# A change to a kernel

A Trainium2 kernel in raw Bass. Each change is traced through the code before it is run; then its result is given, and at the end why.

## The inputs

From the reference program:

~~~python
kernel_name = 'mk_adaln_attn_ffn_d1_seqx_r2_ef2d9a'
~~~

The reference program's inputs, by name, type and shape:

~~~text
x: float32 [2, 2048, 512]
itok_B_0_63: int32 [2]
itok_B_0_8: int32 [2]
L0_cond_W: float32 [64, 512, 512]
L0_cond_b: float32 [64, 512]
L0_attn_w_qkv: float32 [1536, 512]
L0_attn_w_out: float32 [512, 512]
L0_attn_alibi_slopes: float32 [16]
L0_cond2_W1: float32 [10, 512, 128]
L0_cond2_b1: float32 [10, 128]
L0_cond2_W2: float32 [10, 128, 512]
L0_cond2_b2: float32 [10, 512]
L0_cond2_gamma: float32 [10, 512]
L0_cond2_beta: float32 [10, 512]
L0_ffn_weight_int8: int8 [512, 512]
L0_ffn_weight_scale: float32 [512, 1]
L0_ffn_bias: float32 [512]
~~~

## The kernel

This version passes the check below. Parts that the changes do not touch are left out, as marked.

~~~python
from contextlib import ExitStack
import numpy as np
import concourse.bass as bass
from concourse import mybir
ALU = mybir.AluOpType
ACT = mybir.ActivationFunctionType
AX = mybir.AxisListType
F32 = mybir.dt.float32
F32R = mybir.dt.float32r
BF16 = mybir.dt.bfloat16
I32 = mybir.dt.int32
RMAX = bass.bass_isa.ReduceOp.max
P = 128
HG = 4
CH = 512
TT = CH // P
SLOTS = 2
BANKS = 2
EVAC = 2
NORMED = 3
ON_ACT = ("rt", "a", "zt")
STAGED = 3
YRING = 4
GRING = 8
NUM_LAG = 2
LAG = 6
# ... lines 27 to 29 left out
NORM = 6
# ... lines 31 to 36 left out
class Piece:
    def __init__(self, head, kb, q0, width, bank, at):
        self.head, self.kb, self.q0, self.width, self.bank, self.at = head, kb, q0, width, bank, at
class Job:
    def __init__(self, name, parts, after=(), start=0, end=0, lag=EVAC):
        self.name, self.parts, self.after, self.start, self.end, self.lag = name, parts, after, start, end, lag
        self.at = None
        self.index = None
        self.needs = None
def number(jobs):
    i = 0
    for job in jobs:
        if job.parts:
            job.index = i
            i += 1
        job.needs = max([a.index + 1 for a in job.after if a.parts], default=None)
    return jobs
# ... lines 54 to 56 left out
def after_jobs(j, start=0, end=0, late=0, evac=EVAC, normed=NORMED):
    o = Job(("o", j), [0.86] * 4, (), start, end)
    rt = Job(("rt", j), [0.45], (o,), start, late, evac)
    b2 = Job(("b2", j), [], (rt,), start, late, 0)
    a = Job(("a", j), [0.86], (rt,), start, late, evac)
    w2 = Job(("w2", j), [0.86], (a, b2), start, late, evac)
    norm = Job(("norm", j), [], (w2,), start, late, 0)
    zt = Job(("zt", j), [0.45], (norm,), start, late, normed)
    return [o, rt, b2, a, w2, norm, zt]
def woven(jobs_of, tiles, n=2):
    return number([job for j in tiles[::n] for step in zip(*[jobs_of(j + i) for i in range(n)]) for job in step])
def ranks(items):
    n, r = {"dve": 0, "act": 0, "norm": 0}, []
    for job in items:
        eng = "act" if job.name[0] in ON_ACT else "norm" if job.name[0] == "n" else "dve"
        n[eng] += 1
# ... lines 73 to 79 stand in the diff
            self.units.append([len(self.pairs) + i for i in range(len(pairs))])
            self.pairs += pairs
            self.chunk += [c] * len(pairs)
        def both(c, *blocks):
            return [[Piece(2 * p + i, kb, q0, CH - q0, i, sum(CH - q for _, q in blocks[:n]))
                     for i in range(2) for n, (kb, q0) in enumerate(blocks)] for p in range(HG // 2)]
        for c in range(n_chunks):
            self.first.append(len(self.pairs))
            self.first_unit.append(len(self.units))
            for kb in range(TT * c):
                unit(c, *both(c, (kb, 0)))
            d = TT * c
# ... lines 92 to 96 left out
        self.unit_of = [u for u, pairs in enumerate(self.units) for _ in pairs]
        self.has_next = has_next
        made = {}
        for job in others:
            if job.name[0] == "h" and opens:
                made.setdefault(job.name[1] // TT, []).append(job)
        f, end = self.first, len(self.pairs) - 1
        over = [f[3] + 2 * TT * (c + 1) for c in range(2)]
        wanted = [(("q", 1), 0, 0), (("k", 1), 0, 8), (("v", 1), 0, 13)] if opens else []
        wanted += [(("q", 2), f[1] + 1, f[2] - 5), (("k", 2), f[1] + 2, f[2] + 8), (("v", 2), f[1] + 3, f[2] + 10),
                   (("q", 3), f[2] + 1, f[3] - 5), (("k", 3), f[2] + 2, f[3] - 3), (("v", 3), f[2] + 3, f[3])]
        if has_next:
            wanted += [(("q", 0, "next"), f[3] + 1, f[3] + 16), (("k", 0, "next"), over[0] + 1, end - 8),
                       (("v", 0, "next"), over[0] + LAG, end - 6), (("k", 1, "next"), over[1] + 1, end - 4),
                       (("v", 1, "next"), over[1] + LAG, end - 2), (("q", 1, "next"), end - 4, end)]
        projections, staged = [], None
        for name, start, until in wanted:
            after = (made.get(name[1], []) if len(name) == 2 else []) + ([staged] if name[0] != "v" and staged else [])
            projections.append(Job(name, [0.86] * 4, after, start, until, EVAC if name[0] == "v" or not staged else STAGED))
            if name[0] != "v":
                staged = projections[-1]
        norms = [] if opens else [Job(("n", n_chunks - 1, "prev"), [0.86], (), LAG - 1 + NORM, LAG + NORM)]
        norms += [Job(("n", c), [0.86], (), self.last[c] + LAG + NORM, self.last[c] + LAG + NORM + 1) for c in range(n_chunks - 1)]
# ... lines 120 to 127 stand in the diff
        for u, pairs in enumerate(self.units):
            k = pairs[-1] + LAG
            product_at[k % n_pairs] = u - n_units * (k // n_pairs)
        self.late = sorted(u for u in product_at.values() if u < 0)
        for k in range(n_pairs):
            self.events.append(("qk", k))
            left = max(-1.0, min(left, 0.5)) + 0.9 + slack
            while True:
                if current is None:
                    ready = [t for t in tracks if t and t[0].start <= k and
                             all(a.at is not None and (a.at + t[0].lag <= k or t[0].end <= k) for a in t[0].after)]
# ... lines 139 to 144 left out
                    if not tight and t[0].parts and t[0].end > k and len(full) == BANKS and full[0].at + 2 > k:
# ... lines 146 to 153 left out
                if part == len(current.parts):
                    self.events.append(("item" if current.parts else "step", current))
# ... lines 156 to 159 left out
        assert not any(tracks) and current is None
        number(order)
# ... lines 162 to 164 left out
    def item(self, *name):
        return [job.name for job in self.items].index(name)
def adaln_attn_ffn(nc, x, ids_cond, ids_lang, cond_w, cond_b, w_qkv, w_out, slopes, W1, b1, W2, b2,
                   gamma, beta, w8, w8_scale, bias, out):
    B, T, C = x.shape
    NH = slopes.shape[0]
    D = C // NH
    A = W1.shape[2]
    KC = C // P
    NG = NH // HG
    NC = T // CH
    KB = T // P
    assert D * HG == P and NG == KC and A == P and NC == 4 and B == 2
    SCALE = float(np.float32(1.0) / np.sqrt(np.float32(D)))
    plain = Group(NC, [], True)
    first = plain.first + [len(plain.pairs)]
    UNITS, PAIRS = len(plain.units), len(plain.pairs)
    opening = Group(NC, [job for j in range(TT, KB)
                         for job in cond_jobs(j, first[j // TT - 1], first[j // TT] - (12 if j >= 2 * TT else 5))], True, True, 1.5)
    def made_early(tiles, until):
        return [job for j in tiles for job in cond_jobs(j, 4, until)]
    spare_a = Group(NC, made_early(range(0, 6), PAIRS - 4), True, slack=0.5)
    spare_b = Group(NC, made_early(range(6, 12), PAIRS - 4), True, slack=0.5)
    closing = Group(NC, made_early(range(12, KB), first[3] - 1), True, slack=0.5)
    def done_late(tiles, start):
        return [job for j in tiles for job in after_jobs(j, start, PAIRS - 4, PAIRS - 2)]
    joining = Group(NC, done_late(range(0, 5), 8), True, slack=0.7)
# ... lines 192 to 202 stand in the diff
    NPROJ = 3 * HG + 1
    def runs(b):
        return list(enumerate((opening, spare_a, spare_b, closing) if b == 0 else (joining, late_a, late_b, ending)))
    def batch_of(g, name):
        return (0 if g is opening else 1) if name[0] in ("xt", "h") else (1 if g is ending else 0)
    starts, n = {}, (PRO, PRO, 0)
    for b in range(B):
        for hg, g in runs(b):
            starts[b, hg] = n
            n = tuple(v + w for v, w in zip(n, (len(g.items), g.evacs["dve"], g.evacs["act"])))
    REST, REST_DVE, REST_ACT = n
    PRO_JOBS = woven(cond_jobs, range(TT))
    columns = [after_jobs(j) for j in range(DONE, KB)]
    END_JOBS = number([column[s - i] for s in range(len(columns[0]) + TT) for i, column in reversed(list(enumerate(columns)))
# ... lines 217 to 227 stand in the diff
                body(b, hg, b * NG + hg, g, starts[b, hg])
    with ExitStack() as ctx:
        def sb(name, shape, dt=F32):
            return ctx.enter_context(nc.sbuf_tensor(name, shape, dt))
        def sem(name):
            return ctx.enter_context(nc.semaphore(name))
        hT = sb("hT", [P, KC, T])
        kst = sb("kst", [P, HG, T], F32R)
        qmv = sb("qmv", [P, 2, HG, CH], F32R)
        stage = sb("stage", [P, 2, CH], F32R)
        vv = sb("vv", [P, KB, P])
        wT = sb("wT", [P, 3, KC, P])
        oT = sb("oT", [P, NG, T])
        yb = sb("yb", [P, YRING, 2 * CH])
# ... lines 242 to 245 left out
        area = sb("area", [P, 23 * 256])
# ... lines 247 to 256 left out
        stats = sb("stats", [P, PLACES, 6])
        mv = sb("mv", [P, PLACES, 2])
        vare = sb("vare", [P, PLACES])
        half = sb("half", [P, PLACES])
        rstd = sb("rstd", [P, PLACES])
        shift = sb("shift", [P, PLACES])
        amax = sb("amax", [P, B * KB])
# ... lines 264 to 267 left out
        it = ctx.enter_context(nc.psum_tensor("it", [P, BANKS, CH], F32))
        ov = ctx.enter_context(nc.psum_tensor("ov", [P, CH], F32))
        dn = ctx.enter_context(nc.psum_tensor("dn", [P, CH], F32))
        qal = nc.dram_tensor("qal", [NH, 4, T], F32, kind="Internal").ap()
        kal = nc.dram_tensor("kal", [NH, 4, T], F32, kind="Internal").ap()
# ... lines 273 to 292 left out
        s_res = [sem(f"s_res_{i}") for i in range(PLACES)]
# ... lines 294 to 298 left out
        s_item = sem("s_item")
        s_evac = sem("s_evac")
        s_evac_act = sem("s_evac_act")
# ... lines 302 to 309 left out
        s_num = sem("s_num")
        s_pv = sem("s_pv")
# ... lines 312 to 316 left out
        s_b2 = [sem(f"s_b2_{i}") for i in range(PLACES)]
        s_u = [sem(f"s_u_{i}") for i in range(PLACES)]
        s_rstd = [sem(f"s_rstd_{i}") for i in range(PLACES)]
        s_zst = [sem(f"s_zst_{i}") for i in range(PLACES)]
        s_xst = [sem(f"s_xst_{i}") for i in range(PLACES)]
# ... lines 322 to 330 left out
        s_piece = sem("s_piece")
# ... lines 332 to 340 left out
        def views(*sizes):
            at, r = 0, []
            for n in sizes:
                r.append(area[:, at:at + n])
                at += n
            return r
        wc, xin, xT = views(KC * C, 2 * C, KC * 2 * P)
        woT, w1, w2, b2row, res, resT, hid = views(KC * C, KC * A, C, C, 2 * C, KC * 2 * P, 2 * P)
        wc, woT, w1 = (v.rearrange("p (k m) -> p k m", k=KC) for v in (wc, woT, w1))
        xin, res = (v.rearrange("p (t c) -> p t c", t=2) for v in (xin, res))
        xT, resT = (v.rearrange("p (t k n) -> p t k n", t=2, k=KC) for v in (xT, resT))
        hid = hid.rearrange("p (t n) -> p t n", t=2)
        hst = area[:, 8 * C:10 * C].rearrange("p (t k n) -> p t k n", t=2, k=KC)
# ... lines 354 to 364 stand in the diff
        w8_raw = hT[:, :, CH:CH + 2 * C].bitcast(I32)
        woT_s = gb[:, 0:2, :].rearrange("p a n -> p (a n)").rearrange("p (m c) -> p m c", m=KC)
        wqT_s = gb[:, 2:8, :].rearrange("p a n -> p (a n)").rearrange("p (g s k n) -> p g s k n", g=NG, s=3, k=KC)
        w8T_s = area[:, 2 * KC * C:2 * KC * C + KC * C // 2].bitcast(BF16).rearrange("p (m c) -> p m c", m=KC)
# ... lines 369 to 371 left out
        w8T = wT[:, :, :, :].rearrange("p s k n -> p (s k n)").bitcast(BF16)[:, 0:KC * C].rearrange("p (m c) -> p m c", m=KC)
        wsrow = vv[:, 0:4, :].rearrange("p t n -> p (t n)")
        spread = vv[:, 4, :]
        brow = wT[:, :, :, :].rearrange("p s k n -> p (s k n)")[:, KC * C // 2:KC * C // 2 + C]
        tmp = area[:, 0:4 * C].rearrange("p (a c) -> p a c", a=4)
        block = ctx.enter_context(nc.Block())
        x_t = x.rearrange("b (j p) d -> b j p d", p=P)
        out_t = out.rearrange("b (c t p) d -> b c p t d", p=P, t=TT)
        wq_t = w_qkv.rearrange("(s m p) c -> p s m c", s=3, p=P)
        def final(m):
            if m < KB:
# ... lines 383 to 390 stand in the diff
            return (s_bb, ON_POOL.index(m) + 1) if m in ON_POOL else (s_bd, ON_DVE.index(m) + 1)
        brow_k = brow.rearrange("p (k n) -> p k n", k=KC)
        def tmp_k(m):
            return tmp[:, m % 4, :].rearrange("p (k n) -> p k n", k=KC)
        def yview(n):
            return yb[:, n % YRING, :].rearrange("p (h n) -> p h n", h=2)
        def gview(n):
            return gb[:, n % GRING, :].rearrange("p (h n) -> p h n", h=2)
        def products_until(n):
            return n // PAIRS * UNITS + plain.unit_of[n % PAIRS] + 1
        def lagging(g, carry, lag):
            at = {}
            for c in range(NC):
                k = g.last[c] + LAG + lag
# ... lines 405 to 410 left out
        def ops_before(g, G):
            return 2 if g is opening else 2 * NC * G + 4
        def zs_before(b, j):
            order = [job.name[1] for g in ((ending,) if b == B - 1 else LATE) for job in g.items if job.name[0] == "zt"]
            n = KB * b
            return n + (order.index(j - 2) + 1 if j >= 2 else 0)
        @block.sync
        def _(sp):
            def load_x(b, j):
                sp.dma_start(xin[:, j % 2], x_t[b, j]).then_inc(s_x[j % 2], 16)
            def load_res(b, j):
                a, _ = place(b, j)
                sp.dma_start(res[a], x_t[b, j]).then_inc(s_res[a], 16)
            def operand(which, c, hg):
                dst, al = (qmv[:, c % 2].bitcast(F32), qal) if which == 0 else (kst[:, :, c * CH:(c + 1) * CH].bitcast(F32), kal)
                for h in range(HG):
                    src = [stage[h * D:(h + 1) * D, part, :].bitcast(F32) for part in range(2)]
                    for group, part in ((1, 0), (2, which), (3, 1 - which)):
                        sp.dma_start(dst[group * D:(group + 1) * D, h, :], src[part]).then_inc(s_op, 16)
                sp.dma_start(dst[0:4], al[bass.ds(hg * HG, HG), :, c * CH:(c + 1) * CH]
                             .rearrange("h r n -> r h n")).then_inc(s_op, 16)
            def load_made(c):
                chunk = slice(c * CH, (c + 1) * CH)
                sp.dma_start(hT[:, :, chunk], h_d[:, :, chunk]).then_inc(s_hl, 16)
            def keep_outputs(c):
                sp.wait_ge(s_norm, (NG - 1) * NC + c + 1)
                chunk = slice(c * CH, (c + 1) * CH)
                sp.dma_start(o_d[:, :, chunk], oT[:, :, chunk]).then_inc(s_ost, 16)
            def load_outputs(j):
                sp.wait_ge(s_ost, 16 * max(3, j // TT + 1))
# ... lines 441 to 445 left out
            def after_weights(lid):
                def bw(dst, src):
                    sp.dma_start(dst, src).then_inc(s_bw, 16)
# ... lines 449 to 472 left out
            for i, job in enumerate(PRO_JOBS):
                if job.name[0] == "xt":
                    sp.wait_ge(s_item, i + 1)
                    load_x(0, job.name[1] + 2)
            sp.wait_ge(s_evac, 2 * TT + 3 * KC)
# ... lines 478 to 481 left out
            sp.wait_ge(s_evac, 2 * TT + 3 * KC + 1)
            operand(0, 0, 0)
            sp.wait_ge(s_evac, PRO)
# ... lines 485 to 499 left out
            def after(b, job, i, done):
                what, j = job.name
                a, _ = place(b, j)
                tok = slice(j * P, (j + 1) * P)
                if what == "o":
                    if b == 0 and j + 2 < KB:
# ... lines 506 to 517 stand in the diff
                    sp.dma_start((hT if b == B - 1 else z_d)[:, :, tok], resT[a]).then_inc(s_zst[a], 16)
            def group(b, hg, G, g, bases):
                base, dve_base, act_base = bases
                carry = g is not opening
                regroups, backs = lagging(g, carry, REGROUP), lagging(g, carry, ROWS)
                item, k = 0, 0
                if g in (joining, ending):
                    d = b if g is ending else b - 1
                    sp.wait_ge(s_evac, dve_base)
                    after_weights(lids[d])
                    for j in range(2):
                        load_res(d, j)
                    if g is joining:
                        for j in range(2):
                            load_outputs(j)
                if g is spare_a:
                    sp.wait_ge(s_evac, dve_base)
# ... lines 535 to 537 left out
                if g is closing:
                    sp.wait_ge(s_evac, dve_base)
# ... lines 540 to 543 left out
                    made_at = max(g.item("v", 3), g.item("h", KB - 1))
                for e in g.events:
# ... lines 546 to 551 left out
                    if e[0] != "item":
                        continue
                    what, c = e[1].name[0:2]
                    rank = g.ranks[item][1]
                    if what in ("q", "k"):
                        sp.wait_ge(s_evac, dve_base + rank)
                        nhg = hg if len(e[1].name) == 2 else (0 if g is closing else hg + 1)
# ... lines 559 to 568 stand in the diff
                    elif what == "v" and c == NC - 1 and g.has_next:
                        sp.wait_ge(s_item, base + item + 1)
                        nhg = 0 if g is closing else hg + 1
                        sp.dma_start(wT[:, :, :, :], wT_d[bass.ds(nhg, 1)].rearrange("a p s k n -> (a p) s k n")
                                     if not isinstance(nhg, int) else wT_d[nhg]).then_inc(s_wt, 16)
                    elif what == "xt" and c + 2 < KB:
                        sp.wait_ge(s_item, base + item + 1)
                        load_x(batch_of(g, e[1].name), c + 2)
                    elif what == "h" and g is not opening:
                        sp.wait_ge(s_evac, dve_base + rank)
                        sp.dma_start(h_d[:, :, c * P:(c + 1) * P], hst[:, c % 2]).then_inc(s_hst[c % 2], 16)
                    elif what == "n" and (g is joining if len(e[1].name) == 3 else g is closing):
                        keep_outputs(c)
                    elif what in ("o", "zt"):
                        after(batch_of(g, e[1].name), e[1], base + item, (act_base if what == "zt" else dve_base) + rank)
                    if g is closing and item == made_at:
# ... lines 585 to 587 left out
                    item += 1
            for_groups(group)
            def load_sums(i):
                tiles = slice(SUMS[i], SUMS[i + 1])
                sp.dma_start(ring_g[:, tiles.start * C:tiles.stop * C].rearrange("p (j c) -> p j c", c=C),
                             x1_d[tiles].rearrange("j p c -> p j c")).then_inc(s_x1[i], 16)
            projected = max(i for i, job in enumerate(ending.items) if job.name[0] in ("q", "k", "v"))
            sp.wait_ge(s_item, starts[B - 1, NG - 1][0] + projected + 1)
            sp.dma_start(brow, bias.rearrange("(a n) -> a n", a=1).to_broadcast([P, C])).then_inc(s_br, 16)
# ... lines 597 to 605 stand in the diff
            for c in range(NC):
                tok = slice(c * CH, (c + 1) * CH)
                sp.dma_start(z0[:, :, tok], z_d[:, :, tok]).then_inc(s_e0[c], 16)
            for job, (eng, rank) in zip(END_ITEMS, END_RANKS):
                after(B - 1, job, REST + job.index, (REST_ACT if eng == "act" else REST_DVE) + rank)
            for m in range(B * KB):
                n, t = m // TT, m % TT
# ... lines 613 to 618 left out
            sp.wait_ge(s_st, 16 * B * KB)
        @block.gpsimd
        def _(pool):
            pool.memset(ident[:, :], 0.0).then_inc(s_const, 1)
            pool.wait_ge(s_const, 1)
            pool.affine_select(out=ident[:, :], in_=ident[:, :], compare_op=ALU.not_equal, fill=1.0, base=0,
                               pattern=[[-1, P]], channel_multiplier=1).then_inc(s_const, 1)
            pool.iota(idx, pattern=[[1, T]], base=0, channel_multiplier=0).then_inc(s_const, 1)
# ... lines 627 to 630 left out
            pool.affine_select(out=unseen[:, :], in_=unseen[:, :], compare_op=ALU.is_ge, fill=UNSEEN, base=0,
# ... lines 632 to 638 left out
            pool.affine_select(out=heads[:, :], in_=heads[:, :], compare_op=ALU.is_ge, fill=0.0, base=0,
                               pattern=[[1, P]], channel_multiplier=-D).then_inc(s_const, 1)
            pool.wait_ge(s_const, 11)
            pool.affine_select(out=heads[:, :], in_=heads[:, :], compare_op=ALU.is_ge, fill=0.0, base=D - 1,
# ... lines 643 to 645 left out
            pool.memset(kst[0:32, :, :].bitcast(F32), 0.0).then_inc(s_zero, 1)
            def after(b, job, base):
                what, j = job.name
                a, m = place(b, j)
# ... lines 650 to 657 stand in the diff
                    pool.wait_ge(s_rstd[a], 2 * m + 1)
                    pool.tensor_scalar(shift[:, a:a + 1], mv[:, a, 0:1], rstd[:, a:a + 1], -1.0,
                                       ALU.mult, ALU.mult).then_inc(s_rstd[a], 1)
                    pool.wait_ge(s_rstd[a], 2 * m + 2)
                    pool.tensor_scalar(res[a], res[a], rstd[:, a:a + 1], shift[:, a:a + 1],
                                       ALU.mult, ALU.add).then_inc(s_u[a], 1)
            def group(b, hg, G, g, bases):
                base = bases[0]
# ... lines 666 to 671 left out
                for e in g.events:
                    if e[0] in ("qk", "pv") and k is not None:
# ... lines 674 to 677 left out
                    elif e[0] == "step":
                        after(batch_of(g, e[1].name), e[1], base)
                if k is not None:
                    scored(k)
            for_groups(group)
            def biased(m):
                if m >= KB:
# ... lines 685 to 692 stand in the diff
            del sums[:2 * TT]
            for job in END_JOBS:
                if not job.parts:
                    after(B - 1, job, REST)
                    if job.name[0] == "b2":
                        biased(sums.pop(0))
            for m in sums:
                biased(m)
            for m in range(1, B * KB, 2):
                pool.wait_ge(s_o1, m + 1)
                pool.wait_ge(*biased_by(m))
                pool.tensor_tensor(final(m), final(m), tmp_k(m), ALU.add).then_inc(s_ap, 1)
        @block.scalar
        def _(act):
# ... lines 707 to 709 left out
            def after(b, job, item, z_before):
                what, j = job.name
                a, m = place(b, j)
                bank = it[:, item % BANKS] if item < REST else end_bank(item)
                feat = bank.rearrange("p (k n) -> p k n", k=KC)
                act.wait_ge(s_item, item + 1)
                if what == "rt":
                    if m:
                        act.wait_ge(s_zst[a], 16 * m)
                        act.wait_ge(s_amax, z_before)
                    act.activation(resT[a], feat, ACT.Copy).then_inc(s_evac_act, 1)
                elif what == "a":
                    act.wait_ge(s_bw, 16 * 7 * (b + 1))
                    act.activation(hid[a], bank[:, 0:P], ACT.Relu, bias=b1c[:, 0:1]).then_inc(s_evac_act, 1)
                elif what == "zt":
                    for k in range(KC):
                        r = act.activation(resT[a][:, k, :], feat[:, k], ACT.Identity, scale=gam[:, k:k + 1],
                                           bias=bet[:, k:k + 1])
                    r.then_inc(s_evac_act, 1)
            def group(b, hg, G, g, bases):
                after_pair = {}
                k = 0
                for e in g.events:
                    if e[0] == "qk":
                        k = e[1]
                    elif e[0] == "item" and e[1].name[0] in ON_ACT:
                        after_pair.setdefault(k, []).append(e[1])
                for k in range(PAIRS):
                    n = G * PAIRS + k
                    if n >= YRING:
                        act.wait_ge(s_num, n - YRING + 1)
# ... lines 741 to 747 left out
                        d = batch_of(g, job.name)
                        after(d, job, bases[0] + job.index, zs_before(d, job.name[1]))
            act.wait_ge(s_chain, 9)
            act.wait_ge(s_wst, 48)
# ... lines 752 to 757 stand in the diff
            act.wait_ge(s_amr, 3)
# ... lines 759 to 771 stand in the diff
                act.wait_ge(s_q1, n + 1)
                if n >= 4:
                    act.wait_ge(s_mm8, TT * (n - 3))
                act.activation(zq[:, n % 4], zr, ACT.Identity, bias=-MAGIC).then_inc(s_q2, 1)
        @block.tensor
        def _(pe):
            pe.wait_ge(s_const, 2)
            def emptied(i, of, dve_base, act_base, norm_base=0, before=None):
                if i < 0 and before is None:
                    pe.wait_ge(s_evac, dve_base + i + 1)
                elif i < 0:
                    emptied(len(before.items) + i, before.ranks, dve_base - before.evacs["dve"], act_base - before.evacs["act"],
                            norm_base - before.evacs["norm"])
                elif of[i][0] == "dve":
                    pe.wait_ge(s_evac, dve_base + of[i][1])
                elif of[i][0] == "norm":
                    pe.wait_ge(s_norm, norm_base + of[i][1])
                else:
                    pe.wait_ge(s_evac_act, act_base + of[i][1])
            def straight(i):
                if i >= BANKS:
                    pe.wait_ge(s_evac, i - BANKS + 1)
                return it[:, i % BANKS]
            def transposes(dst, srcs):
                for i, s in enumerate(srcs):
                    r = pe.transpose(dst[:, i * P:(i + 1) * P], s, ident[:, :])
                return r
            def compute(bank, job, part, b, G, of, dve_base, act_base, norm_base=0, wT=wT):
                what, c = job.name[0:2]
                ends = dict(start=(part == 0), stop=(part == KC - 1))
                if part == 0:
                    if job.needs:
                        emptied(job.needs - 1, of, dve_base, act_base, norm_base)
                    elif what == "q" and len(job.name) == 2:
                        pe.wait_ge(s_evac, dve_base)
                if what in ("q", "k", "v"):
                    if part == 0 and job.name == ("q", 0, "next"):
                        pe.wait_ge(s_wt, 16 * (G + 1))
                    if what in ("q", "k"):
                        r = pe.matmul(bank, wT[:, "qk".index(what), part, :], hT[:, part, c * CH:(c + 1) * CH], **ends)
                    else:
                        tok = slice(c * CH + part * P, c * CH + (part + 1) * P)
                        for k in range(KC):
                            r = pe.matmul(bank[:, part * P:(part + 1) * P], hT[:, k, tok], wT[:, 2, k, :],
                                          start=(k == 0), stop=(k == KC - 1))
                    return r
                if what == "n":
                    pe.wait_ge(s_row, 16 * ((G - (len(job.name) == 3)) * NC + c + 1))
                    return pe.matmul(bank, heads[:, :], rrow[:, :], start=True, stop=True)
                j = c
                a, m = (j % 2, (b * KB + j) // 2) if what in ("xt", "h") else place(b, j)
                tok = slice(j * P, (j + 1) * P)
                if what == "xt":
                    pe.wait_ge(s_x[a], 16 * (m + 1))
                    r = transposes(bank, [xin[:, a, k * P:(k + 1) * P] for k in range(KC)])
                elif what == "h":
                    if part == 0 and j == 0:
                        pe.wait_ge(s_wc, 32 * (b + 1))
                    for k in range(KC):
                        r = pe.matmul(bank[:, part * P:(part + 1) * P], wc[:, k, part * P:(part + 1) * P],
# ... lines 832 to 839 stand in the diff
                            pe.wait_ge(s_otl[j % 2], 16 * (j // 2 + 1))
                        if j == 0:
                            pe.wait_ge(s_bw, 16 * 7 * (b + 1))
                    o = oT[:, part, tok] if b == B - 1 else otl[:, j % 2, part, :]
                    r = pe.matmul(bank, o, woT[:, part, :], **ends)
# ... lines 845 to 851 stand in the diff
                elif what == "w2":
                    r = pe.matmul(bank, hid[a], w2, start=True, stop=True)
                return r
            def whole(bank, job, b, of, dve_base, act_base):
                for part in range(len(job.parts)):
                    r = compute(bank, job, part, b, 0, of, dve_base, act_base)
                r.then_inc(s_item, 1)
            for i, job in enumerate(PRO_JOBS):
                whole(straight(i), job, 0, ranks(PRO_JOBS)[0], 0, 0)
            i = 2 * TT
            for s in range(3):
                pe.wait_ge(s_raw[0], 16)
                for m in range(KC):
                    transposes(straight(i), [wqkv_raw[:, s, m, k * P:(k + 1) * P] for k in range(KC)]).then_inc(s_item, 1)
                    i += 1
            def project_first(what, i):
                bank = straight(i)
                pe.wait_ge(s_evac, i - (what == "v"))
                for part in range(KC):
                    r = compute(bank, Job((what, 0), []), part, 0, 0, None, 2 * TT, 0, wT=wqT_s[:, 0])
                r.then_inc(s_item, 1)
# ... lines 873 to 876 left out
            for m in range(KC):
                transposes(straight(i), [woT_raw[:, n, m * P:(m + 1) * P] for n in range(KC)]).then_inc(s_item, 1)
                i += 1
            pe.wait_ge(s_w8f, 1)
            for m in range(KC):
                transposes(straight(i), [w8_f[:, n, m * P:(m + 1) * P] for n in range(KC)]).then_inc(s_item, 1)
                i += 1
            project_first("k", i)
            def products(G, g, u):
                i = u % UNITS
                n0 = G * PAIRS + (g.units[i][0] if u >= 0 else plain.units[i][0] - PAIRS)
                pieces = [(n0 + m, piece) for m, k in enumerate(plain.units[i]) for piece in plain.pairs[k]]
                pieces.sort(key=lambda p: (p[1].kb, p[1].head))
                pe.wait_ge(s_num, n0 + len(plain.units[i]))
# ... lines 891 to 895 left out
                r.then_inc(s_pv, 1)
            def group(b, hg, G, g, bases):
                base, dve_base, act_base = bases
                item, carry = 0, g is not opening
                norm_base = max(0, G * NC - 1)
                for e in g.events:
# ... lines 902 to 931 left out
                    elif e[0] == "item":
                        r.then_inc(s_item, 1)
                        item += 1
                    elif e[0] == "pv":
# ... lines 936 to 941 left out
                        if u >= 0 and u == g.first_unit[c] + TT * c:
                            own = c >= 2 or c and not carry
                            pe.wait_ge(s_evac, dve_base + (g.ranks[g.item("v", c)][1] if own else 0))
# ... lines 945 to 951 left out
            pe.wait_ge(s_g, TOTAL)
            pe.wait_ge(s_evac, REST_DVE)
            pe.wait_ge(s_evac_act, REST_ACT)
# ... lines 955 to 960 left out
            pe.wait_ge(s_evac, REST_DVE + END_EVACS["dve"])
            pe.wait_ge(s_evac_act, REST_ACT + END_EVACS["act"])
            pe.wait_ge(s_e, 32)
            for n in range(B * NC):
                pe.wait_ge(s_q2, n + 1)
                for t in range(TT):
                    m = n * TT + t
# ... lines 968 to 974 left out
        def _(dve):
            def empty(name, b, i, done, his, v_free, q_free, k_free, parity=0):
                what, c = name[0:2]
                src = it[:, parity] if not isinstance(i, int) else it[:, i % BANKS] if i < REST else end_bank(i)
                a, m = (c % 2, (b * KB + c) // 2) if what in ("xt", "h") else place(b, c)
                tok = slice(c * P, (c + 1) * P)
                feat = src.rearrange("p (k n) -> p k n", k=KC)
                dve.wait_ge(s_item, i + 1)
                if what == "v":
                    if v_free is not None:
                        dve.wait_ge(s_pv, v_free)
                    dve.tensor_copy(vv[:, c * TT:(c + 1) * TT, :].rearrange("p t n -> p (t n)"), src).then_inc(s_evac, 1)
                elif what in ("q", "k"):
                    scale = SCALE if what == "q" else 1.0
                    free = q_free if what == "q" else k_free
                    if free is not None:
# ... lines 991 to 993 left out
                    dve.tensor_scalar(stage[:, 0, :], src, scale, None, ALU.mult).then_inc(s_hi, 1)
                    dve.wait_ge(s_hi, his + 1)
                    dve.scalar_tensor_tensor(out=stage[:, 1, :], in0=src, scalar=scale, in1=stage[:, 0, :].bitcast(F32),
                                             op0=ALU.mult, op1=ALU.subtract).then_inc(s_evac, 1)
                elif what == "xt":
                    dve.tensor_copy(xT[:, a], feat).then_inc(s_evac, 1)
                elif what == "h":
                    dve.wait_ge(s_wc, 32 * (b + 1))
                    if b:
                        dve.wait_ge(s_hst[a], 16 * (c // 2))
                    dve.tensor_tensor(hst[:, a] if b else hT[:, :, tok], feat,
# ... lines 1005 to 1011 stand in the diff
                    dve.wait_ge(s_evac, done)
                    dve.bn_stats(stats[:, a, :], res[a]).then_inc(s_u[a], 1)
                    dve.wait_ge(s_u[a], 4 * m + 1)
                    dve.bn_aggr(mv[:, a, :], stats[:, a, :]).then_inc(s_u[a], 1)
                    dve.wait_ge(s_u[a], 4 * m + 2)
                    dve.tensor_scalar(vare[:, a:a + 1], mv[:, a, 1:2], LN_EPS, None, ALU.add).then_inc(s_u[a], 1)
            def largest(b, j, done):
                a, _ = place(b, j)
                dve.wait_ge(s_evac_act, done)
                dve.tensor_reduce(amax[:, b * KB + j:b * KB + j + 1], resT[a].rearrange("p k n -> p (k n)"), AX.X,
# ... lines 1022 to 1030 left out
            link(dve.tensor_scalar(kst[0:NH, 1, :], idx[0:NH, :], 0.0, slp[:, 0:1], ALU.mult, ALU.add))
            link(dve.tensor_copy(kst[0:NH, 2, :], kst[0:NH, 0, :].bitcast(F32)))
            link(dve.tensor_tensor(slp[:, 1:2], slp[:, 0:1], kst[0:NH, 1, 0:1].bitcast(F32), ALU.subtract))
            link(dve.tensor_scalar(kst[0:NH, 3, :], idx[0:NH, :], 0.0, slp[:, 1:2], ALU.mult, ALU.add))
# ... lines 1035 to 1038 left out
            for i, job in enumerate(PRO_JOBS):
                empty(job.name, 0, i, i + 1, 0, None, None, None)
            i = 2 * TT
            for s in range(3):
                for m in range(KC):
                    dve.wait_ge(s_item, i + 1)
                    dve.tensor_copy(wqT_s[:, m, s].rearrange("p k n -> p (k n)"), it[:, i % BANKS]).then_inc(s_evac, 1)
# ... lines 1046 to 1050 left out
            dve.tensor_copy(w8_f, w8_raw[:, :, 0:2 * C:2]).then_inc(s_w8f, 1)
            for m in range(2 * KC):
                dve.wait_ge(s_item, i + 1)
                dst = woT_s[:, m, :] if m < KC else w8T_s[:, m - KC, :]
                dve.tensor_copy(dst, it[:, i % BANKS]).then_inc(s_evac, 1)
# ... lines 1056 to 1058 left out
            def numerator(n):
                dve.wait_ge(s_y2, n + 1)
                dve.wait_ge(s_g2, n + 1)
                dve.tensor_tensor(gview(n), gview(n), yview(n), ALU.add).then_inc(s_num, 1)
# ... lines 1063 to 1066 left out
            def output(G, hg, g, u, c, first_one):
                dve.wait_ge(s_pv, G * UNITS + u + 1)
# ... lines 1069 to 1074 left out
                dve.tensor_scalar(den[:, :], dn[:, :], SOFT_EPS, None, ALU.add).then_inc(s_out, 1)
# ... lines 1076 to 1078 left out
            def divide(i, bank, G, hg, c):
                dve.wait_ge(s_item, i + 1)
                o = out_slice(hg, c)
                dve.tensor_tensor(o, o, bank, ALU.mult).then_inc(s_norm, 1)
            def group(b, hg, G, g, bases):
                base, dve_base, act_base = bases
# ... lines 1085 to 1087 left out
                item, his = 0, 0
# ... lines 1089 to 1111 left out
                def scored(k):
                    n = G * PAIRS + k
                    if n >= GRING:
                        dve.wait_ge(s_pv, products_until(n - GRING))
# ... lines 1116 to 1124 left out
                for e in g.events:
# ... lines 1126 to 1130 left out
                    elif e[0] == "item":
# ... lines 1132 to 1137 left out
                        elif e[1].name[0] == "zt":
                            reduced.append((k, batch_of(g, e[1].name), e[1].name[1], act_base + rank))
                        his += e[1].name[0] in ("q", "k")
                        item += 1
                    elif e[0] == "pv":
# ... lines 1143 to 1145 left out
                        if u % UNITS in g.last_unit:
                            c = g.last_unit.index(u % UNITS)
                            if u >= 0:
                                output(G, hg, g, u, c, g is opening and c == 0)
                            else:
                                output_prev(G, prev_hg, u, c)
                if k is not None:
# ... lines 1153 to 1155 left out
            def output_prev(G, hg, u, c):
                dve.wait_ge(s_pv, G * UNITS + u + 1)
                dve.wait_ge(s_den, 16 * ((G - 1) * NC + c))
                if G == NG + 1:
                    dve.wait_ge(s_ost, 16 * NC)
                dve.tensor_copy(out_slice(hg, c), ov[:, :])
                dve.tensor_scalar(den[:, :], dn[:, :], SOFT_EPS, None, ALU.add).then_inc(s_out, 1)
            for_groups(group)
            for n in range(TOTAL - NUM_LAG, TOTAL):
                numerator(n)
            dve.wait_ge(s_pv, B * NG * UNITS)
            dve.wait_ge(s_den, 16 * (B * NG * NC - 1))
            n = 0
            for t in range(TT):
                cols = slice(t * P, (t + 1) * P)
                dve.tensor_scalar(den[:, cols], dn[:, cols], SOFT_EPS, None, ALU.add).then_inc(s_last, 1)
                dve.wait_ge(s_last, n + 1)
                dve.reciprocal(den[:, cols], den[:, cols]).then_inc(s_last, 1)
                dve.wait_ge(s_last, n + 2)
                dve.tensor_tensor(out_slice(NG - 1, NC - 1)[:, cols], ov[:, cols], den[:, cols], ALU.mult).then_inc(s_piece, 1)
                n += 2
# ... lines 1177 to 1194 stand in the diff
            dve.tensor_reduce(am[:, 0:1], amax[:, :], AX.X, ALU.max).then_inc(s_amx, 1)
            dve.wait_ge(s_amx, 1)
            dve.tensor_copy(spread, am[:, 0:1].to_broadcast([P, P])).then_inc(s_amx, 1)
            dve.wait_ge(s_mx, 1)
# ... lines 1199 to 1205 left out
            for j in range(DONE, KB):
                biased(j)
            dve.wait_ge(s_amr, 4)
            for m in range(0, B * KB, 2):
# ... lines 1210 to 1216 left out
                dve.tensor_tensor(final(m), final(m), tmp_k(m), ALU.add).then_inc(s_ad, 1)
# ... lines 1218 to 1235 left out
~~~

## The check

Each version is built for the chip and then run in the instruction-level simulator with its race detector on. The run must end, and the outputs must be finite and agree with the reference within bounds. A version can fail by a data race, a semaphore race, a deadlock, NaN or inf, wrong values, a read of memory that it has not written, or a refusal by the build. The simulator fills memory that was never written with NaN and refuses most reads of bytes that still belong to an earlier tile. The race detector takes semaphore waits and drains, with what follows from them, as order. Queue order serves between TensorE's matmuls and transposes, except in the row-tile case below; on another engine it does not order a compute instruction's write after an earlier compute instruction's read, whatever the distance. It also counts as data races, when nothing orders them, two engines on one PSUM bank and 32-partition quadrant, reads included; two matmuls from different row tiles of one tiling mode into one bank and quadrant; and two Pool instructions in which different Q7 cores both read or both write the same 16 partitions, the cores being counted from each operand's start partition. A wait on an engine's compute instruction covers its earlier compute instructions. Most reads of SBUF or PSUM bytes last written under another tensor's name are refused, padding included.

## Change 1, to the kernel above

~~~diff
--- before.py
+++ after.py
@@ -73,7 +73,7 @@
         r.append((eng, n[eng]))
     return r, n
 class Group:
-    def __init__(self, n_chunks, others, has_next, opens=False, slack=0.0, tight=False, apart=()):
+    def __init__(self, n_chunks, others, has_next, opens=False, slack=0.0, tight=False):
         self.pairs, self.chunk, self.units, self.first, self.last = [], [], [], [], []
         self.first_unit, self.last_unit = [], []
         def unit(c, *pairs):
@@ -120,8 +120,7 @@
         for job in others:
             if job.name[0] == "o":
                 job.after += tuple(n for n in norms if n.name[1] == job.name[1] // TT and (len(n.name) == 3 or not has_next))
-        tracks = [[job for job in others if job.name[1] % 2 == i and job.name[1] not in apart] for i in range(2)]
-        tracks += [[job for job in others if job.name[1] == j] for j in apart] + [projections, norms]
+        tracks = [[job for job in others if job.name[1] % 2 == 0], [job for job in others if job.name[1] % 2], projections, norms]
         self.events, current, part, left, order = [], None, 0, 0.0, []
         n_pairs, n_units = len(self.pairs), len(self.units)
         product_at = {}
@@ -192,11 +191,9 @@
     late_a = Group(NC, done_late(range(5, 11), 1), True, slack=0.7)
     late_b = Group(NC, done_late(range(11, KB), 1), True, slack=0.7)
     LATE = (joining, late_a, late_b)
-    DONE = KB - TT
-    APART = DONE - 2
+    DONE = KB - TT - 2
     ending = Group(NC, [job for j in range(DONE) for job in
-                        after_jobs(j, first[j // TT + 1] + LAG + NORM, first[NC] - 9 + j - KB + TT, first[NC] - 1, 1, 2)], False, slack=1.0, tight=True,
-                   apart=range(APART, DONE))
+                        after_jobs(j, first[j // TT + 1] + LAG + NORM, first[NC] - 9 + j - KB + TT, first[NC] - 1, 1, 2)], False, slack=1.0, tight=True)
     TOTAL = B * NG * PAIRS
     SETUP = 3 * KC + 2 * KC
     PRO = SETUP + 2 * TT + 3
@@ -217,11 +214,11 @@
                        if 0 <= s - i < len(column)])
     END_ITEMS = [job for job in END_JOBS if job.parts]
     END_RANKS, END_EVACS = ranks(END_ITEMS)
-    PLACES = 2 + KB - APART
+    PLACES = 2 + KB - DONE
     def place(b, j):
-        return (2 + j - APART, 0) if b == B - 1 and j >= APART else (j % 2, (b * KB + j) // 2)
+        return (2 + j - DONE, 0) if b == B - 1 and j >= DONE else (j % 2, (b * KB + j) // 2)
     def tiles_in(a):
-        return 1 if a >= 2 else (B * KB - (KB - APART)) // 2
+        return 1 if a >= 2 else (B * KB - (KB - DONE)) // 2
     def for_groups(body):
         for b in range(B):
             for hg, g in runs(b):
@@ -354,11 +351,12 @@
         otl = oT[:, NG - 1, 0:2 * C].rearrange("p (t k n) -> p t k n", t=2, k=NG)
         ring_y = yb[:, :, :].rearrange("p a n -> p (a n)")
         ring_g = gb[:, :, :].rearrange("p a n -> p (a n)")
-        late_h = [hT[:, k, DONE * P:KB * P] for k in range(KC)]
-        res = [res[:, a] for a in range(2)] + late_h[0:2] + [ring_y[:, i * C:(i + 1) * C] for i in range(KB - DONE)]
-        hid = [hid[:, a] for a in range(2)] + [stage[:, i, 0:P].bitcast(F32) for i in range(2)] + [area[:, 7 * C + i * P:7 * C + (i + 1) * P] for i in range(KB - DONE)]
-        resT = [resT[:, a] for a in range(2)] + [h.rearrange("p (k n) -> p k n", k=KC) for h in late_h[2:4]] + [
-                ring_y[:, (KB - DONE + i) * C:(KB - DONE + i + 1) * C].rearrange("p (k n) -> p k n", k=KC) for i in range(KB - DONE)]
+        res = [res[:, a] for a in range(2)] + [ring_y[:, i * C:(i + 1) * C] for i in range(KB - DONE)]
+        hid = [hid[:, a] for a in range(2)] + [area[:, 7 * C + i * P:7 * C + (i + 1) * P] for i in range(KB - DONE)]
+        resT = [resT[:, a] for a in range(2)] + [v.rearrange("p (k n) -> p k n", k=KC) for v in
+                                                 [ring_y[:, i * C:(i + 1) * C] for i in range(KB - DONE, 2 * YRING)] +
+                                                 [vv[:, 2 * TT + i * TT:2 * TT + (i + 1) * TT, :].rearrange("p t n -> p (t n)") for i in range(2)] +
+                                                 [area[:, 9 * C + i * C:9 * C + (i + 1) * C] for i in range(2)]]
         wqkv_raw = oT[:, 0:3, :].rearrange("p s (m c) -> p s m c", m=KC)
         woT_raw = oT[:, 3, :].rearrange("p (m c) -> p m c", m=KC)
         w8_f = hT[:, :, T - C:T]
@@ -383,8 +381,9 @@
                 return oT[:, :, m * P:(m + 1) * P]
             return ring_g[:, (m - KB) * C:(m - KB + 1) * C].rearrange("p (k n) -> p k n", k=KC)
         SUMS = [0, 2 * ((TOTAL - sum(len(pairs) for pairs in plain.units[-3:])) % GRING), KB - TT, KB]
-        ON_POOL = list(range(2 * TT)) + list(range(KB + 2 * TT, 2 * KB))
-        ON_DVE = list(range(2 * TT, DONE)) + list(range(KB, KB + 2 * TT)) + list(range(DONE, KB))
+        AHEAD = 2 * (KB - DONE) - (DONE - 2 * TT)
+        ON_POOL = list(range(2 * TT)) + list(range(KB + AHEAD, 2 * KB))
+        ON_DVE = list(range(2 * TT, DONE)) + list(range(KB, KB + AHEAD)) + list(range(DONE, KB))
         def loaded(m):
             return next(s_x1[i] for i in range(len(SUMS) - 1) if m - KB < SUMS[i + 1])
         def biased_by(m):
@@ -506,12 +505,10 @@
                         sp.wait_ge(s_item, i + 1)
                         load_outputs(j + 2)
                     sp.wait_ge(s_evac, done)
-                    if b == B - 1:
-                        sp.dma_start(oT[:, :, tok], res[a].rearrange("p (k n) -> p k n", k=KC)).then_inc(s_xst[a], 16)
-                    else:
+                    if b == 0:
                         sp.dma_start(x1_d[j], res[a]).then_inc(s_xst[a], 16)
                 elif what == "zt":
-                    if j + 2 < (APART if b == B - 1 else KB):
+                    if j + 2 < (DONE if b == B - 1 else KB):
                         sp.wait_ge(s_item, i + 1)
                         load_res(b, j + 2)
                     sp.wait_ge(s_evac_act, done)
@@ -559,10 +556,6 @@
                         if e[1].name == ("q", 1, "next"):
                             sp.wait_ge(s_qk, (G + 1) * PAIRS)
                         operand("qk".index(what), c, nhg)
-                    elif what == "v" and c == NC - 1 and g is ending:
-                        sp.wait_ge(s_item, base + item + 1)
-                        for j in range(APART, DONE):
-                            load_res(b, j)
                     elif what == "v" and c == 2 and g is closing:
                         sp.wait_ge(s_item, base + item + 1)
                         load_made(c)
@@ -597,9 +590,10 @@
             sp.dma_start(w8T, w8T_d).then_inc(s_e, 16)
             sp.wait_ge(s_pv, B * NG * UNITS - 3)
             load_sums(0)
-            sp.wait_ge(s_pv, B * NG * UNITS)
+            sp.wait_ge(s_num, TOTAL)
             for j in range(DONE, KB):
                 load_res(B - 1, j)
+            sp.wait_ge(s_pv, B * NG * UNITS)
             for i in range(1, len(SUMS) - 1):
                 load_sums(i)
             sp.dma_start(wsrow, w8_scale.rearrange("n a -> a n").to_broadcast([P, C])).then_inc(s_e, 16)
@@ -650,8 +644,12 @@
                 if what == "b2":
                     pool.wait_ge(s_bw, 16 * 7 * (b + 1))
                     pool.wait_ge(s_item, base + job.needs)
-                    pool.wait_ge(s_xst[a], 16 * (m + 1))
-                    pool.tensor_tensor(res[a], res[a], b2row, ALU.add).then_inc(s_b2[a], 1)
+                    if b == B - 1:
+                        pool.tensor_tensor(res[a].rearrange("p (k n) -> p k n", k=KC), oT[:, :, j * P:(j + 1) * P],
+                                           b2row.rearrange("p (k n) -> p k n", k=KC), ALU.add).then_inc(s_b2[a], 1)
+                    else:
+                        pool.wait_ge(s_xst[a], 16 * (m + 1))
+                        pool.tensor_tensor(res[a], res[a], b2row, ALU.add).then_inc(s_b2[a], 1)
                 elif what == "norm":
                     pool.wait_ge(s_u[a], 4 * m + 3)
                     pool.tensor_tensor(rstd[:, a:a + 1], vare[:, a:a + 1], half[:, a:a + 1], ALU.pow).then_inc(s_rstd[a], 1)
@@ -685,8 +683,7 @@
                     pool.wait_ge(loaded(m), 16)
                 pool.tensor_tensor(final(m), final(m), brow_k, ALU.add).then_inc(s_bb, 1)
             pool.wait_ge(s_br, 16)
-            for a in range(2):
-                pool.wait_ge(s_xst[a], 16 * tiles_in(a))
+            pool.wait_ge(s_evac_act, REST_ACT)
             sums = list(ON_POOL)
             for m in sums[:2 * TT]:
                 biased(m)
@@ -752,6 +749,8 @@
             for_groups(group)
             for n in range(TOTAL - NUM_LAG, TOTAL):
                 one_plus_g_squared(n)
+            for a in range(2):
+                act.wait_ge(s_zst[a], 16 * tiles_in(a))
             for job, (eng, rank) in zip(END_ITEMS, END_RANKS):
                 if eng == "act":
                     after(B - 1, job, REST + job.index, 0)
@@ -759,13 +758,10 @@
             for n in range(B * NC):
                 c = n % NC
                 if n < NC:
-                    for a in (range(PLACES - TT) if c * TT < DONE else range(PLACES - TT, PLACES)):
+                    for a in ((0, 1) if n == 0 else range(2, 2 + (n + 1) * TT - DONE) if (n + 1) * TT > DONE else ()):
                         act.wait_ge(s_zst[a], 16 * tiles_in(a))
                 else:
                     act.wait_ge(s_e0[c], 16)
-                if n == 2:
-                    for a in range(PLACES - TT, PLACES):
-                        act.wait_ge(s_zst[a], 16)
                 z = (hT[:, :, :] if n < NC else z0)[:, :, c * CH:(c + 1) * CH]
                 zr = hT[:, :, c * CH:(c + 1) * CH]
                 act.activation(zr, z, ACT.Identity, scale=am[:, 3:4], bias=MAGIC).then_inc(s_q1, 1)
@@ -832,8 +828,8 @@
                                       xT[:, a, k, :], start=(k == 0), stop=(k == KC - 1))
                 elif what == "o":
                     if part == 0:
-                        if b == B - 1 and j >= DONE:
-                            pe.wait_ge(s_piece, j - DONE + 1)
+                        if b == B - 1 and j >= KB - TT:
+                            pe.wait_ge(s_piece, j - KB + TT + 1)
                         elif b == B - 1:
                             pe.wait_ge(s_norm, ((b + 1) * NG - 1) * NC + j // TT + 1)
                         else:
@@ -845,7 +841,7 @@
                 elif what in ("rt", "zt"):
                     if what == "zt":
                         pe.wait_ge(s_u[a], 4 * (m + 1))
-                    r = transposes(bank, [res[a][:, k * P:(k + 1) * P] for k in range(KC)])
+                    r = transposes(bank, [oT[:, k, tok] if what == "rt" and b == B - 1 else res[a][:, k * P:(k + 1) * P] for k in range(KC)])
                 elif what == "a":
                     for k in range(KC):
                         r = pe.matmul(bank[:, 0:P], w1[:, k, :], resT[a][:, k, :], start=(k == 0), stop=(k == KC - 1))
@@ -1005,7 +1001,8 @@
                                       cbias[:, :].unsqueeze(2).to_broadcast([P, KC, P]), ALU.add).then_inc(s_evac, 1)
                 elif what == "o":
                     dve.wait_ge(s_res[a], 16 * (m + 1))
-                    dve.tensor_tensor(res[a], src, res[a], ALU.add).then_inc(s_evac, 1)
+                    dst, r = (oT[:, :, tok], res[a].rearrange("p (k n) -> p k n", k=KC)) if b == B - 1 else (res[a], res[a])
+                    dve.tensor_tensor(dst, feat if b == B - 1 else src, r, ALU.add).then_inc(s_evac, 1)
                 elif what == "w2":
                     dve.wait_ge(s_b2[a], m + 1)
                     dve.tensor_tensor(res[a], src, res[a], ALU.add).then_inc(s_evac, 1)
@@ -1177,18 +1174,15 @@
             def biased(m):
                 if m >= KB:
                     dve.wait_ge(loaded(m), 16)
-                elif m >= DONE:
-                    dve.wait_ge(s_xst[place(B - 1, m)[0]], 16)
                 dve.tensor_tensor(final(m), final(m), brow_k, ALU.add).then_inc(s_bd, 1)
             dve.wait_ge(s_br, 16)
-            for a in range(PLACES - TT):
-                dve.wait_ge(s_xst[a], 16 * tiles_in(a))
+            dve.wait_ge(s_evac_act, REST_ACT)
             for job, (eng, rank) in zip(END_ITEMS, END_RANKS):
                 if eng == "dve":
                     empty(job.name, B - 1, REST + job.index, REST_DVE + rank, None, None, None, None)
                     if job.name[0] == "o":
-                        for i in range(3):
-                            biased(ON_DVE[(job.name[1] - DONE) * 3 + i])
+                        for i in range(2):
+                            biased(ON_DVE[(job.name[1] - DONE) * 2 + i])
                 elif job.name[0] == "zt":
                     largest(B - 1, job.name[1], REST_ACT + rank)
             dve.wait_ge(s_amax, B * KB)
~~~

### Trace

1. Hunks in order.
- `Group.__init__` loses `apart`; the "others" go back to two parity tracks.
- `DONE = KB - TT - 2`, and `APART` goes. With KB = 16 and TT = 4, DONE goes from 12 to 10.
- `PLACES = 2 + KB - DONE`, `place` and `tiles_in` are keyed on DONE.
- `res`, `hid`, `resT` get new views for places 2 to 7, on `yb`, `area` and `vv`.
- `AHEAD` resizes `ON_POOL` and `ON_DVE`.
- SP: the `s_xst` store for b = 1 goes; `load_res` is bounded by DONE; the loads after "v" in `ending` go; the late loads wait on `s_num`.
- Pool: b2 reads `oT` for b = 1; the `s_xst` waits become `s_evac_act`.
- ACT: new `s_zst` waits before the end items and changed ones in the quantise loop.
- PE: `s_piece` is indexed by KB - TT; "rt" transposes `oT`.
- DVE: "o" writes `oT`; the `s_xst` waits go; two `biased` calls per "o" instead of three.

2. Sizes. NC = 4 and CH = 512 give T = 2048. KC = NG = 4, as `runs` lists four groups per batch, so C = 512. `ring_y` holds 4 * 1024 = 8C. `area` holds 5888 = 11.5C: woT 0..4C, w1 to 5C, w2 to 6C, b2row to 7C, res 7C..9C, resT 9C..11C, hid 11C..11.5C. The list lengths are res 2 + 6, hid 2 + 6, resT 2 + 2 + 2 + 2, all equal to PLACES = 8. The highest new views end at 11C and at tile 16 of `vv`, so everything is in bounds.

3. Tracks and places. `place(1, j)` for j = 10..15 gives a = 2..7, m = 0. For a = 0, 1 there are 8 tiles in batch 0 and 5 in batch 1, and `tiles_in` = (32 - 6) // 2 = 13. The counts match. The scheduler's deciding lines are partly left out, so whether its closing assert holds with two tracks cannot be checked; `ending` has two tiles fewer than before.

4. Does the "o" write into `oT[:, :, tok]` race with the matmul reading the same columns? DVE runs `dve.wait_ge(s_item, i + 1)`, and the "o" item is posted on its last matmul, so all four `oT[:, part, tok]` reads are over. The "rt" transposes follow through `emptied(job.needs - 1, ...)`, a wait on that DVE evacuation. Pool's b2 waits `s_item, base + job.needs`, the rt item, which is later still. Its write of `res[a]` is thereby after DVE's read of `res[a]`. This closes.

5. Do the new aliases collide? `hid` for places 2 to 7 covers 7C..8.5C, old res[0] and part of res[1]. Their last readers are the PE zt transposes of tiles 8 and 9, and ACT waits on those items for its own zt. No reload follows, since `j + 2 < DONE` fails at j = 8. `resT` for places 6 and 7 lies over resT[0], resT[1]. The stores out are covered by ACT's new `s_zst[a]` waits. DVE's `largest` for tiles 8 and 9 precedes the end "o" evacuations in DVE's program, and PE waits on those before rt 14 and 15. `vv` tiles 8..15 are free because DVE passes `s_pv, B * NG * UNITS` before any end "o". `ring_y` slots 0..5 are loaded after `s_num, TOTAL`. No race is visible.

6. Bias lists. AHEAD = 12 - 2 = 10, so `ON_DVE` has 2 + 10 + 6 entries. Six "o" items take two each, indices 0..11, and the rest, 10..15, follow in the final loop. `ON_POOL` has 8 + 6, one per end b2. That agrees.

7. `s_piece`: tiles 12..15 wait 1..4, with four increments. Tiles 10 and 11 wait `s_norm` = 7 * 4 + 2 + 1 = 31. One norm for each earlier chunk gives 31, since the last chunk is divided through `s_piece`. Satisfied.

8. Is the end job list complete with more columns? `columns = [after_jobs(j) for j in range(DONE, KB)]` now has six columns, i = 0..5, each of seven jobs: o, rt, b2, a, w2, norm, zt. The unchanged line is `for s in range(len(columns[0]) + TT)`, so s runs 0..10, with the filter `0 <= s - i < len(column)`. For i = 0, zt (position 6) comes at s = 6. For i = 4 it comes at s = 10. For i = 5 (j = 15), norm comes at s = 10 and zt needs s = 11, which is never reached. With four columns the largest s needed was 9, so the bound used to be enough. The job zt of tile 15 is therefore absent from `END_JOBS`, `END_ITEMS` and `END_RANKS`.

9. Consequences. All engines build from these lists, so PE, ACT and SP agree on the shorter count, and their item and evacuation waits are consistent. DVE calls `largest` only at `elif job.name[0] == "zt"`, so tile (1, 15) is never reduced. The final `dve.wait_ge(s_amax, B * KB)` wants 32. The increment on `largest` is left out, but 32 tiles at one each is the natural reading under which the passing kernel meets this wait. One call fewer leaves 31, and DVE stops there.

10. Independent check through ACT. At n = 3, `range(2, 2 + (n + 1) * TT - DONE)` is 2..7, and `act.wait_ge(s_zst[a], 16 * tiles_in(a))` for a = 7 wants 16. `s_zst[7]` is raised only by SP's "zt" branch for tile 15, which does not exist. So this wait could not end either, even if DVE got past its own. ACT in fact stands earlier, at the scale handshake that DVE never feeds.

11. Does a builder check catch the missing job? No printed line asserts that `END_JOBS` is complete; `number` merely counts what it is given. The unmet waits are plain semaphore values with no increment left to come.

12. Weighing. The aliases, counts and orders traced in 4 to 7 hold on the printed lines. The dropped zt of tile 15 is certain on every schedule: DVE waits for a 32nd maximum that is never produced, and the output loops behind it stay blocked. The forecast is a hang near the end of the run.

Verdict before the run: it deadlocks (chance of passing: 3 in 100).

### Result

The version deadlocked.

~~~text
DeadlockException: Deadlock detected!
simulate(): machine quiescent with 19 timeline(s) still parked — deadlock:
  core 0 I-15459: parked on SemWait { wait: SyncWait { sync_type: semaphore, id: 189, ant_name: Some("s_amx"), wait_mode: sem_ge_imm, wait_value: Some(2), wait_reg: None }, receive_overhead_ns: 29 }
  core 0 I-1603: parked on SemWait { wait: SyncWait { sync_type: semaphore, id: 208, ant_name: Some("s_ad"), wait_mode: sem_ge_imm, wait_value: Some(1), wait_reg: None }, receive_overhead_ns: 0 }
  core 0 I-20330: parked on SemWait { wait: SyncWait { sync_type: semaphore, id: 188, ant_name: Some("s_amax"), wait_mode: sem_ge_imm, wait_value: Some(32), wait_reg: None }, receive_overhead_ns: 7 }
[cut]
~~~

## Trying a fix

Step 8 found this fault: the bound of `s` drops zt of tile 15. The `s_amax` line, wanting 32, is DVE's final wait from step 9; the waits on `s_amx` for 2 and `s_ad` for 1 lie downstream. The message is cut after three entries.

~~~diff
--- before.py
+++ after.py
@@ -211,5 +211,5 @@
     PRO_JOBS = woven(cond_jobs, range(TT))
     columns = [after_jobs(j) for j in range(DONE, KB)]
-    END_JOBS = number([column[s - i] for s in range(len(columns[0]) + TT) for i, column in reversed(list(enumerate(columns)))
+    END_JOBS = number([column[s - i] for s in range(len(columns[0]) + len(columns) - 1) for i, column in reversed(list(enumerate(columns)))
                        if 0 <= s - i < len(column)])
     END_ITEMS = [job for job in END_JOBS if job.parts]
~~~

With seven jobs and six columns, `s` now runs 0 to 11, so zt of tile 15 is built, reduced and stored. That supplies the 32nd maximum and the increment of `s_zst[7]`. Every engine takes its item and evacuation counts from the same list, so they move together. The remaining risk is a race or wrong value in the output phase, which the deadlock hid, over left-out views such as `z0` and `zq` or the banks of `end_bank`. Chance of passing: 78 in 100.

The patched version passed the check.

The pass confirms that the bound was the only fault the check could see, and that the output phase behind it raises none; it was not run on a chip. The patch cures the fault, gives up nothing of the change and adds no wait beyond those of the job it restores. The cause's "DVE's final wait" is loose to the point of false: `dve.wait_ge(s_amx, 1)` and `dve.wait_ge(s_mx, 1)` follow it. No other printed place needs mending.

## Why change 1 failed

A skewed list of n columns with L jobs each needs L + n - 1 steps. The bound has to follow `len(columns)`, which `DONE` sets, and not `TT`. Before the change `DONE = KB - TT` made the column count equal to `TT`, which gave one step more than needed. The Trainium skill's page on debugging hangs names unsatisfiable semaphore waits as a cause, so a chip would likely hang too; not run.

The trace in hindsight. Step 8 decided it, and step 9 carried it to the wait that parked. Step 9's "only" holds for the end loop alone: the tiles of the groups are queued in `reduced`, in lines partly left out. Step 3 left the scheduler's closing assert open; the simulator run of the failing version shows that the build got past it. Step 9 inferred one `s_amax` increment per `largest` call from a left-out line, and both runs agree. Step 10's earlier ACT stop rests partly on unprinted handshake lines, with `act.wait_ge(s_amr, 3)` printed. The aliases closed in steps 4 and 5 stand unchanged in the patched version, and the checker raised nothing against them.

To carry over. When a change alters how many columns a skewed, pipelined job list has, recompute the last step of the last column against the loop bound, especially where the bound uses a constant such as `TT` that merely equalled the old column count.
